# A change to a kernel

A Trainium2 kernel in raw Bass. Each change is traced through the code before it is run; then its result is given, and at the end why.

## The inputs

From the reference program:

~~~python
kernel_name = 'mk_early_fusion_d1_tok_img1024_r4_b3f18a'
~~~

The reference program's inputs, by name, type and shape:

~~~text
x: float32 [32, 3, 224, 224]
txt: float32 [32, 77, 256]
L0_tok_W: float32 [768, 256]
L0_tok_bias: float32 [256]
L0_tok_ln1_g: float32 [768]
L0_tok_ln1_b: float32 [768]
L0_tok_ln2_g: float32 [256]
L0_tok_ln2_b: float32 [256]
L0_attn_w_in: float32 [512, 256]
L0_attn_b_in: float32 [512]
L0_attn_A: float32 [256, 64]
L0_attn_Bm: float32 [256, 64]
L0_attn_Cm: float32 [256, 64]
L0_attn_Dv: float32 [256]
L0_attn_w_out: float32 [256, 256]
L0_attn_b_out: float32 [256]
L0_attn_g_norm: float32 [256]
L0_ffn_w_gate: int32 [768, 256]
L0_ffn_w_up: int32 [768, 256]
L0_ffn_w_down: int32 [256, 768]
~~~

## The kernel

This version passes the check below. Parts that the changes do not touch are left out, as marked.

~~~python
import numpy as np
import concourse.bass as bass
from concourse import mybir
from contextlib import ExitStack
FP32 = mybir.dt.float32
FP16 = mybir.dt.float16
INT32 = mybir.dt.int32
BF16 = mybir.dt.bfloat16
ACT = mybir.ActivationFunctionType
ALU = mybir.AluOpType
B = 32
CH, IMG, PATCH = 3, 224, 16
ROW = IMG // PATCH
NTXT = 77
L = ROW * ROW + NTXT
D, S, HID = 256, 64, 768
DB = D // 128
HB = HID // 128
STEPS = ROW // 2
TOK = B * STEPS
PT = TOK // 2
IMG_GROUPS = ROW
GROUPS = -(-L // ROW)
# ... lines 24 to 26 left out
CHUNKS = 8
DL = 16
CW = DL * B
SLOTS = STEPS * CHUNKS
LAG = 3
NU = 3
KF = CH * PATCH * PATCH // 128
RAWP = CH * B
X_SCALE, B_SCALE = 16.0, 64.0
U_SCALE = X_SCALE * B_SCALE
EPS = 1e-5
RMS_EPS = 1e-6
DEQUANT = 1.0 / 127.0
EXACT = 256.0
# ... lines 41 to 46 stand in the diff
    t[:, C_ID:C_ID + 128] = np.eye(128)
    for a in range(RAWP):
        for c in range(CH):
            t[a, C_AVG + c * B + a % B] = 1.0 / CH
# ... lines 51 to 57 left out
def build(nc, x, txt, W, tok_bias, ln1_g, ln1_b, ln2_g, ln2_b, w_in, b_in, A, Bm, Cm, Dv, w_out, b_out,
# ... lines 59 to 62 left out
    y_scr = nc.dram_tensor("y_scr", [STEPS, 4, DL, 2, DB * B], FP32).ap()
    ctx = ExitStack()
    with ctx:
        def sb(name, shape, dt=FP32):
            return ctx.enter_context(nc.sbuf_tensor(name, shape, dt))
        def sem(name):
            return ctx.enter_context(nc.semaphore(name))
        cst = sb("cst", [128, C_COLS])
# ... lines 71 to 93 left out
        raw_s = sb("raw_s", [RAWP, 7, ROW])
# ... lines 95 to 104 left out
        ln_s = sb("ln_s", [PT, 3, 2])
# ... lines 106 to 113 left out
        yT = sb("yT", [128, STEPS, DB, B])
# ... lines 115 to 131 left out
        P = [ctx.enter_context(nc.psum_tensor(f"P{n}", [128, 512], FP32)) for n in range(3)]
# ... lines 133 to 208 left out
        def setup_vector(dve):
# ... lines 210 to 238 left out
            dve.tensor_tensor(rows[:, 0, :], P[2][0:PT, 0:D], rows[:, 0, :], ALU.add).then_inc(s_row, 1)
# ... lines 240 to 242 left out
            dve.tensor_copy(c_sum, P[2][:, 0:1]).then_inc(s_sum, 1)
# ... lines 244 to 251 left out
        def setup_gpsimd(gp):
            gp.memset(h[:, :, :].rearrange("p c n -> p (c n)").bitcast(INT32), 0).then_inc(s_zero, 1)
            gp.wait_ge(s_half, 1)
            gpsimd_body(gp, -1, **AHEAD)
            gp.memset(stage[:, STAGED:WORDS].bitcast(INT32), 0)
            gp.wait_ge(s_ev, len(turns))
            gp.memset(stage[:, STAGED // 2:STAGED].bitcast(INT32), 0)
        def setup_tensor(pe):
# ... lines 260 to 265 left out
            for f in range(KF):
                mm = pe.matmul(P[2][0:PT, 0:D], b1_rep[:, f, :], tok_w[:, f, :], start=(f == 0), stop=(f == KF - 1))
            mm.then_inc(s_bias, 1)
# ... lines 269 to 275 stand in the diff
                if n == INTS:
                    pe.wait_ge(s_flt, 1)
                for k, src in enumerate(blocks):
                    mm = pe.transpose(P[n % 2][:, k * 128:k * 128 + 128], src, ident)
                mm.then_inc(s_tr, 1)
                if n == INTS:
                    pe.wait_ge(s_rep, 2)
                    pe.wait_ge(s_sum, 1)
                    pe.matmul(P[2][0:1, 0:1], large[:, 1:2], ones[:, 0:1], start=True, stop=True).then_inc(s_large, 1)
        def setup_scalar(sc):
            scalar_body(sc, -1, **AHEAD)
            for n, (blocks, dst, scale) in enumerate(turns):
                sc.wait_ge(s_tr, n + 1)
                sc.activation(dst, P[n % 2][:, 0:128 * len(blocks)], ACT.Copy, scale=scale).then_inc(s_ev, 1)
# ... lines 290 to 292 left out
        raw_small = sem("raw_small")
        raw_rstd = sem("raw_rstd")
# ... lines 295 to 305 left out
        ln_small = sem("ln_small")
        ln_rstd = sem("ln_rstd")
# ... lines 308 to 311 left out
        xf_done = sem("xf_done")
        x_hi_done = sem("x_hi_done")
        x_lo_done = sem("x_lo_done")
        gf_done = sem("gf_done")
# ... lines 316 to 327 left out
        y_wr = sem("y_wr")
        y_ld = sem("y_ld")
# ... lines 330 to 334 left out
        attn_done = sem("attn_done")
# ... lines 336 to 340 left out
        fxT_done = sem("fxT_done")
# ... lines 342 to 347 left out
        act_hi_done = sem("act_hi_done")
        act_lo_done = sem("act_lo_done")
        down_ps = sem("down_ps")
# ... lines 351 to 361 stand in the diff
            return slot % NU
        def bank_user(slot):
            if slot >= NU:
                return slot - NU
            return max(n for n in range(SLOTS) if bank_of(n) == bank_of(slot)) - SLOTS
        def halves(t):
            return t.rearrange("b (t two) d -> two b t d", two=2)
        def sync_body(sp, i, image, ahead, pre, scan, post, down, steps, last_pre=False, last_down=False):
            r, g, s, q, d = i + 1, i, i - 1, i - 2, i - 3
            if ahead:
                sp.wait_ge(norm_even, r * STEPS)
                sp.sem_inc(passed, 1)
                sp.wait_ge(norm_odd, r * STEPS)
                sp.sem_inc(passed, 1)
                sp.dma_start(raw[:, :, :, :], raw_rows(x, r)).then_inc(raw_in, 16)
            if post:
                sp.wait_ge(y_out, (q + 1) * 2)
                sp.sem_inc(passed, 1)
                if due(q * 16):
                    sp.wait_ge(y_ld, q * 16)
                    sp.sem_inc(passed, 1)
                for c4 in range(4):
                    for d2 in range(2):
                        p0 = c4 * 32 + d2
                        sp.dma_start(y_scr[:, c4, :, d2, :],
                                     y_fx[p0:p0 + 2 * STEPS - 1:2, :].rearrange("p (l n) -> p l n", l=DL)).then_inc(y_wr, 16)
                sp.wait_ge(gate_wr, (q + 1) * 16)
                sp.sem_inc(passed, 1)
                if due(q * HB):
                    sp.wait_ge(ffn_u_ps, q * HB)
                    sp.sem_inc(passed, 1)
                sp.dma_start(gate_fx[:, :].rearrange("p (a n) -> p a n", a=2), gate_scr[q]).then_inc(gate_ld, 16)
                sp.wait_ge(y_wr, (q + 1) * 128)
                sp.sem_inc(passed, 1)
                sp.dma_start(yT[:, :, :, :].rearrange("p t k b -> p t (k b)"),
                             y_scr.rearrange("t c l two n -> (c l two) t n")).then_inc(y_ld, 16)
            if pre and not image:
                sp.wait_ge(tok_wr, g * 16)
                sp.sem_inc(passed, 1)
                sp.wait_ge(xa_done, g * 2)
                sp.sem_inc(passed, 1)
                t0 = (g - IMG_GROUPS) * ROW
                if last_pre:
                    for par in range(2):
                        for b in range(B):
                            n = (LAST + 1 - par) // 2
                            sp.dma_start(tok[(b % 16) * STEPS:(b % 16) * STEPS + n, par * 2 + b // 16, :],
                                         txt[b, t0 + par:t0 + par + 2 * n - 1:2, :]).then_inc(txt_in, 16)
                else:
                    src = halves(txt[:, bass.ds(t0, ROW), :])
                    for par in range(2):
                        for hf in range(2):
                            sp.dma_start(tok[:, par * 2 + hf, :], src[par][hf * 16:hf * 16 + 16]).then_inc(txt_in, 16)
            if down:
                for pair in range(2):
                    sp.wait_ge(out_done, d * 2 + pair + 1)
                    sp.sem_inc(passed, 1)
                    for hf in range(2):
                        k = pair * 2 + hf
                        if last_down:
                            n = (LAST + 1 - pair) // 2
                            t0 = d * ROW + pair
                            for b in range(16):
                                sp.dma_start(out[hf * 16 + b, t0:t0 + 2 * n - 1:2, :],
                                             res[b * STEPS:b * STEPS + n, k, :]).then_inc(stored, 16)
# ... lines 427 to 429 left out
            if post:
                if due(q * 64):
                    sp.wait_ge(stored, q * 64)
                    sp.sem_inc(passed, 1)
                sp.wait_ge(tok_wr, (q + 1) * 16)
                sp.sem_inc(passed, 1)
                sp.dma_start(res[:, :, :], tok_scr[q]).then_inc(res_ld, 16)
            if scan and steps > EARLY:
                sp.wait_ge(scan_wr, (s + 1) * 64)
                sp.sem_inc(passed, 1)
                if due(s * SLOTS):
                    sp.wait_ge(driven, s * SLOTS)
                    sp.sem_inc(passed, 1)
                load_diag(sp, EARLY, STEPS, diag_late)
            if pre:
# ... lines 445 to 450 left out
                else:
                    sp.wait_ge(txt_in, (g - IMG_GROUPS + 1) * 64)
                    sp.sem_inc(passed, 1)
                sp.dma_start(tok_scr[g], tok[:, :, :]).then_inc(tok_wr, 16)
                sp.wait_ge(x_hi_done, g + 1)
                sp.sem_inc(passed, 1)
                sp.wait_ge(x_lo_done, g + 1)
                sp.sem_inc(passed, 1)
                if due(g * 256):
                    sp.wait_ge(diag_early, g * 256)
                    sp.sem_inc(passed, 1)
                    sp.wait_ge(diag_late, g * 256)
                    sp.sem_inc(passed, 1)
# ... lines 464 to 468 left out
                sp.sem_inc(passed, 1)
                if scan:
                    sp.wait_ge(driven, s * SLOTS + EARLY * CHUNKS)
                    sp.sem_inc(passed, 1)
                load_diag(sp, 0, EARLY, diag_early)
                sp.wait_ge(gate_done, (g + 1) * 3)
                sp.sem_inc(passed, 1)
                sp.dma_start(gate_scr[g], gate_o[:, :, :, :].rearrange("p a k t -> p a (k t)")).then_inc(gate_wr, 16)
        def load_diag(sp, t0, t1, done):
            for l in range(DL):
                sp.dma_start(x_diag[l * 8:l * 8 + 8, :, l, t0 * B:t1 * B],
                             scan_scr.rearrange("(c l two) r t -> l (two r) c t", c=CHUNKS, two=2)[l][:, :, t0 * B:t1 * B])\
# ... lines 481 to 486 stand in the diff
                    dve.wait_ge(squashed, s * SLOTS + bank_user(slot) + 1)
                dve.tensor_tensor(U[bank_of(slot)][:, :].rearrange("p (l b) -> p l b", b=B),
                                  h[:, c, :].rearrange("p (l b) -> p l b", b=B),
                                  a_col[:, c * DL:c * DL + DL].unsqueeze(2).to_broadcast([128, DL, B]),
                                  ALU.mult).then_inc(grown, 1)
            def raw_patch(w):
                dve.wait_ge(raw_in, (r + 1) * 16)
                dve.bn_stats(raw_st[:, w, :], raw[:, :, w, :]).then_inc(raw_stats, 1)
            def raw_means():
                dve.wait_ge(raw_stats, (r + 1) * ROW)
                dve.sem_inc(passed, 1)
                for w in range(ROW):
# ... lines 499 to 505 stand in the diff
                dve.tensor_tensor(raw_s[:, 2, :], raw_s[:, 1, :], raw_s[:, 1, :], ALU.mult).then_inc(raw_small, 1)
                dve.wait_ge(raw_small, r * 6 + 3)
# ... lines 508 to 514 stand in the diff
                    .then_inc(raw_small, 1)
            def tok_stats(pair):
                n = g * 16 + pair * 8
                dve.wait_ge(tok_ps, g * 2 + pair + 1)
                if pair == 0:
                    if due(g * 16):
                        dve.wait_ge(tok_wr, g * 16)
                for k in range(2):
                    dve.tensor_tensor(tok[:, pair * 2 + k, :], P[2 - pair][0:PT, k * D:k * D + D], rows[:, 0, :], ALU.add)\
                        .then_inc(tok_small, 1)
                for k in range(2):
                    dve.wait_ge(tok_small, n + 1 + k)
                    dve.bn_stats(tok_st[:, pair * 2 + k, :], tok[:, pair * 2 + k, :]).then_inc(tok_small, 1)
                dve.wait_ge(tok_small, n + 4)
                dve.sem_inc(passed, 1)
                for k in range(2):
                    dve.bn_aggr(tok_mv[:, pair * 2 + k, :], tok_st[:, pair * 2 + k, :]).then_inc(tok_small, 1)
                dve.wait_ge(tok_small, n + 6)
                dve.tensor_scalar(tok_s[:, 0, pair * 2:pair * 2 + 2], tok_mv[:, pair * 2:pair * 2 + 2, 1], EPS, None,
                                  ALU.add).then_inc(tok_small, 1)
            def tok_shift(pair):
                dve.wait_ge(tok_rstd, g * 2 + pair + 1)
                dve.scalar_tensor_tensor(tok_s[:, 2, pair * 2:pair * 2 + 2], tok_mv[:, pair * 2:pair * 2 + 2, 0], -1.0,
                                         tok_s[:, 1, pair * 2:pair * 2 + 2], ALU.mult, ALU.mult).then_inc(tok_small, 1)
            def ln_stats():
# ... lines 540 to 552 left out
            def ln_shift():
# ... lines 554 to 556 left out
            def x_low_part():
# ... lines 558 to 562 left out
            def skip_term():
# ... lines 564 to 569 left out
            def silu():
# ... lines 571 to 573 left out
            def attn_bias():
# ... lines 575 to 579 left out
            def res_stats():
# ... lines 581 to 583 left out
            def res_variance():
# ... lines 585 to 589 left out
                dve.tensor_scalar(res_s[:, 0, :], res_mv[:, :, 1], EPS, None, ALU.add).then_inc(res_small, 1)
            def res_shift():
# ... lines 592 to 594 left out
            def ffn_silu(k):
                dve.wait_ge(fth_done, q * HB + k + 1)
                if due(q * HB + k):
                    dve.wait_ge(act_done, q * HB + k)
                dve.scalar_tensor_tensor(fsg[:, :], fth[:, :], 1.0, P[0][:, 0:4 * PT], ALU.add, ALU.mult)\
                    .then_inc(fsg_done, 1)
            def ffn_product(k):
                dve.wait_ge(ffn_u_ps, q * HB + k + 1)
                dve.wait_ge(fsg_done, q * HB + k + 1)
                dve.scalar_tensor_tensor(act[:, k, :], fsg[:, :], ACT_SCALE * 0.5 * DEQUANT * DEQUANT, P[1][:, 0:4 * PT],
                                         ALU.mult, ALU.mult).then_inc(act_done, 1)
            def fx_low_part(j):
                dve.wait_ge(fxT_done, q * 4 + 2 * j + 2)
                dve.tensor_tensor(fx_lo[:, j, :], fxT[:, j, :], fx_hi[:, j, :], ALU.subtract).then_inc(fx_lo_done, 1)
            def finish(pair):
                dve.wait_ge(down_ps, d * 2 + pair + 1)
                dve.scalar_tensor_tensor(res[:, pair * 2:pair * 2 + 2, :],
                                         P[pair][0:PT, :].rearrange("p (k d) -> p k d", k=2), DEQUANT / ACT_SCALE,
                                         res[:, pair * 2:pair * 2 + 2, :], ALU.mult, ALU.add).then_inc(out_done, 1)
            txt_count = ((g - IMG_GROUPS) * 64 + 2 * B * 16 if isinstance(g, int) and g == GROUPS - 1
                         else (g - IMG_GROUPS + 1) * 64)
# ... lines 616 to 668 stand in the diff
                sc.activation(h[:, c, :], U[bank_of(slot)][:, :], ACT.Tanh, scale=1.0 / U_SCALE).then_inc(squashed, 1)
            def y_copy(k):
                sc.wait_ge(y_ps, q + 1)
                if due(q * 128):
                    sc.wait_ge(y_wr, q * 128)
                sc.activation(y_sb[:, :, k, :], Y[k][:, :].rearrange("p (l b) -> p l b", b=B), ACT.Copy).then_inc(y_out, 1)
            def normalise(t):
                w = 2 * t
                sc.wait_ge(raw_small, (r + 1) * 6)
                sc.activation(rawn[:, w, :].rearrange("p (y x) -> p y x", x=PATCH), raw[:, :, w, :], ACT.Identity, scale=raw_s[:, 5, w:w + 1],
                              bias=raw_s[:, 6, w:w + 1]).then_inc(norm_even, 1)
            def xT_copy(n):
                hf, par, t0, nt = turn_part(n)
                sc.wait_ge(turned_ps, g * 8 + n + 1)
                sc.activation(
                    xT[:, hf * CH:hf * CH + CH, par, :].rearrange("p c (b t) -> p t c b", t=STEPS)[:, t0:t0 + nt],
                    P[turn_bank(n)][:, 0:nt * RAWP].rearrange("p (t c b) -> p t c b", c=CH, b=B),
                    ACT.Copy).then_inc(xT_done, 1)
            def tok_normalise(pair):
                sc.wait_ge(tok_small, g * 16 + pair * 8 + 8)
                for k in range(pair * 2, pair * 2 + 2):
                    sc.activation(tok[:, k, :], tok[:, k, :], ACT.Identity, scale=tok_s[:, 1, k:k + 1],
                                  bias=tok_s[:, 2, k:k + 1]).then_inc(tok_norm, 1)
            def ln_apply():
                sc.wait_ge(ln_small, (g + 1) * 6)
                for k in range(2):
                    sc.activation(xa[:, k, :], tok[:, k, :], ACT.Identity, scale=ln_s[:, 1, k:k + 1],
                                  bias=ln_s[:, 2, k:k + 1]).then_inc(xa_done, 1)
            def xaT_copy():
# ... lines 698 to 702 left out
            def x_copy():
# ... lines 704 to 708 left out
                for k in range(DB):
                    sc.activation(xf[:, k, :].rearrange("p (t b) -> p t b", b=B), bank_in_step_order(k),
                                  ACT.Identity, bias=cols[:, k:k + 1]).then_inc(xf_done, 1)
                sc.wait_ge(xf_done, (g + 1) * 2)
# ... lines 713 to 715 left out
            def gate_copy():
                sc.wait_ge(proj_ps, g * 2 + 2)
                for k in range(DB):
                    sc.activation(gf[:, k, :].rearrange("p (t b) -> p t b", b=B), bank_in_step_order(k),
                                  ACT.Identity, bias=cols[:, 2 + k:3 + k]).then_inc(gf_done, 1)
                sc.wait_ge(gf_done, (g + 1) * 2)
                sc.activation(gth[:, :, :], gf[:, :, :], ACT.Tanh, scale=0.5).then_inc(gth_done, 1)
            def fx_apply(k):
                sc.wait_ge(res_small, (q + 1) * 10)
                sc.activation(fx[:, k, :], res[:, k, :], ACT.Identity, scale=res_s[:, 1, k:k + 1],
                              bias=res_s[:, 2, k:k + 1]).then_inc(fx_done, 1)
            def fxT_copy(j):
                sc.wait_ge(fx_ps, q * 2 + j + 1)
                sc.activation(fxT[:, j, :], P[2 * j][:, 0:4 * PT], ACT.Copy).then_inc(fxT_done, 1)
                sc.activation(fx_hi[:, j, :], P[2 * j][:, 0:4 * PT], ACT.Copy).then_inc(fxT_done, 1)
            def ffn_tanh(k):
                sc.wait_ge(ffn_g_ps, q * HB + k + 1)
                if due(q * HB + k):
                    sc.wait_ge(fsg_done, q * HB + k)
                sc.activation(fth[:, :], P[0][:, 0:4 * PT], ACT.Tanh, scale=0.5 * DEQUANT).then_inc(fth_done, 1)
            def act_high_part(k):
                sc.wait_ge(act_done, q * HB + k + 1)
                sc.activation(act_hi[:, k, :], act[:, k, :], ACT.Copy).then_inc(act_hi_done, 1)
            for slot in range(SLOTS):
# ... lines 740 to 771 stand in the diff
            def rsqrt(dst, src, parts, n):
                return gp.tensor_tensor(dst, src, half_th[0:parts, :].to_broadcast([parts, n]), ALU.pow)
            if post:
                gp.wait_ge(y_ld, (q + 1) * 16)
                gp.wait_ge(gate_ld, (q + 1) * 16)
                y = yT[:, :, :, :].rearrange("p t k b -> p k t b")
                gp.tensor_tensor(y, y, gate_i[:, 0, :, :].rearrange("p k (t b) -> p k t b", b=B), ALU.add).then_inc(z_sum, 1)
                gp.wait_ge(z_sum, q + 1)
                if due(q):
                    gp.wait_ge(attn_ps, q)
                gp.tensor_tensor(zT[:, :, :].rearrange("p k (b t) -> p k t b", t=STEPS),
                                 y, gate_i[:, 1, :, :].rearrange("p k (t b) -> p k t b", b=B), ALU.mult).then_inc(z_done, 1)
            if post:
                gp.wait_ge(res_ld, (q + 1) * 16)
                gp.wait_ge(attn_done, q + 1)
                both = res[:, :, :].rearrange("p (a k) d -> p a (k d)", a=2)
                gp.tensor_tensor(both, both, attn[:, :, :].rearrange("p k d -> p (k d)").unsqueeze(1)
# ... lines 789 to 797 stand in the diff
                    gp.wait_ge(raw_small, r * 6 + 6)
                    gp.sem_inc(passed, 1)
                gp.tensor_scalar(rawn[:, w, :].rearrange("p (y x) -> p y x", x=PATCH), raw[:, :, w, :],
                                 raw_s[:, 5, w:w + 1], raw_s[:, 6, w:w + 1], ALU.mult, ALU.add).then_inc(norm_odd, 1)
            def act_low_part(k):
                gp.wait_ge(act_hi_done, q * HB + k + 1)
                gp.tensor_tensor(act_lo[:, k, :], act[:, k, :], act_hi[:, k, :], ALU.subtract).then_inc(act_lo_done, 1)
            def token_tiles(pair):
                two = tok[:, pair * 2:pair * 2 + 2, :]
                gp.wait_ge(tok_norm, g * 4 + pair * 2 + 2)
                gp.tensor_tensor(two, two, rows[:, 1, :].unsqueeze(1).to_broadcast([PT, 2, D]), ALU.mult)\
                    .then_inc(tok_g, 1)
                gp.wait_ge(tok_g, g * 2 + pair + 1)
                gp.tensor_tensor(two, two, rows[:, 2, :].unsqueeze(1).to_broadcast([PT, 2, D]), ALU.add)\
                    .then_inc(tok_done, 1)
            def token_rstd(pair):
                gp.wait_ge(tok_small, g * 16 + pair * 8 + 7)
                rsqrt(tok_s[:, 1, pair * 2:pair * 2 + 2], tok_s[:, 0, pair * 2:pair * 2 + 2], PT, 2).then_inc(tok_rstd, 1)
            if pre and image:
# ... lines 817 to 824 stand in the diff
            if pre and image:
                token_rstd(1)
                token_tiles(1)
# ... lines 828 to 835 stand in the diff
        def turn_bank(n):
            return (2, 1, 0)[n % 3]
        def whole_part(w):
# ... lines 839 to 844 stand in the diff
                if slot == 0:
                    pe.wait_ge(diag_early, (s + 1) * 256)
                if slot == EARLY * CHUNKS:
                    pe.wait_ge(diag_late, (s + 1) * 256)
# ... lines 849 to 855 stand in the diff
                    if due((s - 1) * 2 + c // 4 + 1):
                        pe.wait_ge(y_out, (s - 1) * 2 + c // 4 + 1)
# ... lines 858 to 873 stand in the diff
                if par == 0:
                    pe.wait_ge(norm_even, g * STEPS + t0 + nt)
                else:
                    pe.wait_ge(norm_odd, g * STEPS + t0 + nt)
                if n == 0 and due(g * 2):
                    pe.wait_ge(gf_done, g * 2)
                if n == 1:
                    if down:
                        pe.wait_ge(out_done, d * 2 + 2)
                    elif due(g * 16 - 6):
                        pe.wait_ge(tok_small, g * 16 - 6)
                if n >= 3:
                    pe.wait_ge(xT_done, g * 8 + n - 2)
                for k in range(nt):
                    w = 2 * (t0 + k) + par
                    mm = pe.transpose(P[turn_bank(n)][:, k * RAWP:k * RAWP + RAWP], rawn[:, w, hf * 128:hf * 128 + 128],
                                      cst[0:RAWP, C_ID:C_ID + RAWP])
                mm.then_inc(turned_ps, 1)
# ... lines 892 to 899 stand in the diff
                                   start=(f == 0), stop=(f == KF - 1))
                if f0 == KF - 2 and k % 2:
# ... lines 902 to 910 stand in the diff
                        mm = pe.transpose(P[2][:, (j * 2 + k) * PT:(j * 2 + k + 1) * PT], xa[:, k, j * 128:j * 128 + 128],
                                          cst[0:PT, C_ID:C_ID + PT])
                mm.then_inc(xa_ps, 1)
# ... lines 914 to 921 stand in the diff
                                   start=(j == 0), stop=(j == DB - 1))
                if k == DB - 1:
                    mm.then_inc(proj_ps, 1)
            def attend(k):
                pe.wait_ge(z_done, q + 1)
                if pre and image:
                    pe.wait_ge(xT_done, g * 8 + 6)
                elif down:
                    pe.wait_ge(out_done, d * 2 + 1)
                for j in range(DB):
                    mm = pe.matmul(P[0][0:PT, k * D:k * D + D], zT[:, j, k * PT:k * PT + PT], out_w[:, j, :],
                                   start=(j == 0), stop=(j == DB - 1))
                if k == 1:
                    mm.then_inc(attn_ps, 1)
            def turn_fx(j):
# ... lines 937 to 945 stand in the diff
                                      cst[0:PT, C_ID:C_ID + PT])
                mm.then_inc(fx_ps, 1)
            def ffn(k, which):
                if k == 0 and which == 0:
                    pe.wait_ge(fxT_done, (q + 1) * 4)
# ... lines 951 to 956 left out
                if k > 0 and which == 0:
                    pe.wait_ge(fsg_done, q * HB + k)
                if k > 0 and which == 1:
                    pe.wait_ge(act_done, q * HB + k)
# ... lines 961 to 971 left out
            def shrink(k, f0):
                if k == 0 and f0 == 0:
                    pe.wait_ge(act_lo_done, (d + 1) * HB)
                bank = P[k // 2][0:PT, (k % 2) * D:(k % 2) * D + D]
                for f in range(f0, f0 + 3):
                    if general:
                        mm = pe.matmul(bank, act[:, f, k * PT:k * PT + PT], down_w[:, f, :],
                                       start=(f == 0), stop=(f == HB - 1))
                    else:
                        half = whole_part(down_w[:, f, :])
                        pe.matmul(bank, act_hi[:, f, k * PT:k * PT + PT], half, start=(f == 0), stop=False)
                        mm = pe.matmul(bank, act_lo[:, f, k * PT:k * PT + PT], half, start=False, stop=(f == HB - 1))
                if f0 and k % 2:
                    mm.then_inc(down_ps, 1)
            for slot in range(SLOTS):
# ... lines 987 to 1022 stand in the diff
        HEAD = [dict(IMAGE, scan=False, post=False, down=False), dict(IMAGE, post=False, down=False),
                dict(IMAGE, down=False)]
        LAST_IMAGE = dict(IMAGE, ahead=False)
        TAIL = [dict(TEXT, pre=False, steps=LAST_STEPS), dict(TEXT, pre=False, scan=False),
                dict(TEXT, pre=False, scan=False, post=False)]
# ... lines 1028 to 1038 left out
        def sync_bodies(sp):
# ... lines 1040 to 1049 left out
            sp.wait_ge(stored, (GROUPS - 1) * 64 + 64 * 16)
# ... lines 1051 to 1108 left out
~~~

## The check

Each version is built for the chip and then run in the instruction-level simulator with its race detector on. The run must end, and the outputs must be finite and agree with the reference within bounds. A version can fail by a data race, a semaphore race, a deadlock, NaN or inf, wrong values, a read of memory that it has not written, or a refusal by the build. The simulator fills memory that was never written with NaN and refuses most reads of bytes that still belong to an earlier tile.

## Change 1, to the kernel above

~~~diff
--- before.py
+++ after.py
@@ -41,6 +41,8 @@
 ACT_SCALE = 2.0 ** -6
 C_ID, C_AVG, C_HI, C_LO, C_D0, C_D1, C_READ = 0, 128, 224, 225, 226, 227, 228
 C_COLS = C_READ + STEPS * 32
+def span(first, end):
+    return tuple(range(first, end))
 def constant_table():
     t = np.zeros((128, C_COLS), np.float32)
     p = np.arange(128)
@@ -269,7 +271,7 @@
             pe.wait_ge(s_row, 1)
             pe.matmul(P[2][:, 0:1], c_dup, ones[:, 0:1], start=True, stop=True).then_inc(s_csum, 1)
             for n, (blocks, _, _) in enumerate(turns):
-                if n == 1:
+                if n == 0:
                     pe.wait_ge(raw_small, 5)
                 if n >= 2:
                     pe.wait_ge(s_ev, n - 1)
@@ -351,11 +353,33 @@
         out_done = sem("out_done")
         stored = sem("stored")
         passed = sem("passed")
-        FFN_GATE, FFN_UP = (32, 34, 36, 39, 43, 48), (33, 35, 37, 42, 45, 50)
-        FFN_TANH, FFN_HIGH = (33, 35, 37, 40, 44, 49), (37, 39, 41, 45, 50, 53)
-        FFN_SILU, FFN_PRODUCT = (35, 37, 39, 42, 46, 51), (36, 38, 40, 43, 47, 52)
-        EMBED = (18, 19, 20, 21, 22, 23, 24, 25, 26, 27, 30, 31)
-        NORMALISE = (31, 32, 34, 43, 46, 51, 52)
+        PLANS = {
+            True: dict(
+                shrink=span(1, 9), turn=span(9, 17), attend=(17, 18), average=(23, 26),
+                embed=(19, 20, 21, 22, 23, 24, 25, 26, 27, 28, 29, 32), turn_fx=(30, 31),
+                ffn_gate=(35, 38, 42, 45, 48, 50), ffn_up=(37, 39, 43, 46, 49, 51),
+                turn_xa=(39,), project=(41, 41, 44, 47),
+                finish=(7, 11), raw_patch=span(8, 8 + ROW), raw_means=(22,), raw_deviation=(25,), raw_variance=(28,),
+                attn_bias=(21,), res_stats=(26,), res_variance=(27,), res_shift=(30,), fx_low_part=(33, 34),
+                tok_stats=(28, 35), tok_shift=(31, 39), ln_stats=(37,), ln_shift=(40,), raw_shift=(43,),
+                x_low_part=(45,), skip_term=(46,), silu=(53,),
+                ffn_silu=(38, 41, 45, 48, 51, 53), ffn_product=(40, 42, 46, 49, 52, 54),
+                y_copy=(2, 3), xT_copy=span(10, 18), fx_apply=(28, 28, 29, 29), fxT_copy=(31, 32),
+                tok_normalise=(30, 39), ln_apply=(38,), xaT_copy=(40,), x_copy=(42,), gate_copy=(50,),
+                ffn_tanh=(36, 39, 43, 46, 49, 51), act_high_part=(41, 43, 47, 50, 53, 55),
+                normalise=(43, 44, 46, 47, 50, 53, 54)),
+            False: dict(
+                shrink=span(1, 9), attend=(15, 17), turn_fx=(30, 31),
+                ffn_gate=(35, 38, 41, 44, 47, 50), ffn_up=(36, 39, 42, 45, 48, 51),
+                turn_xa=(16,), project=(18, 19, 33, 34),
+                finish=(7, 11), attn_bias=(20,), res_stats=(26,), res_variance=(27,), res_shift=(30,),
+                fx_low_part=(34, 35), ln_stats=(12,), ln_shift=(16,), x_low_part=(24,), skip_term=(25,), silu=(39,),
+                ffn_silu=(38, 41, 44, 47, 50, 53), ffn_product=(39, 42, 45, 48, 51, 54),
+                y_copy=(2, 3), fx_apply=(28, 28, 29, 29), fxT_copy=(31, 32),
+                ln_apply=(15,), xaT_copy=(17,), x_copy=(20,), gate_copy=(35,),
+                ffn_tanh=(36, 39, 42, 45, 48, 51), act_high_part=(41, 44, 47, 50, 53, 55))}
+        def parts_at(plan, name, slot):
+            return [n for n, at in enumerate(plan.get(name, ())) if at == slot]
         def due(count):
             return not (isinstance(count, int) and count <= 0)
         def bank_of(slot):
@@ -481,6 +505,7 @@
                     .then_inc(done, 16)
         def vector_body(dve, i, image, ahead, pre, scan, post, down, steps):
             r, g, s, q, d = i + 1, i, i - 1, i - 2, i - 3
+            plan = PLANS[image]
             def grow(slot):
                 t, c = divmod(slot, CHUNKS)
                 if due(s * SLOTS + bank_user(slot) + 1):
@@ -499,7 +524,7 @@
                     dve.bn_aggr(raw_mv[:, w, :], raw_st[:, w, :]).then_inc(raw_aggr, 1)
             def raw_deviation():
                 dve.wait_ge(avg_ps, r * 2 + 1)
-                dve.tensor_copy(raw_s[:, 0, :], P[1][0:RAWP, 0:ROW]).then_inc(raw_small, 1)
+                dve.tensor_copy(raw_s[:, 0, :], P[0][0:RAWP, 0:ROW]).then_inc(raw_small, 1)
                 dve.wait_ge(raw_small, r * 6 + 1)
                 dve.tensor_tensor(raw_s[:, 1, :], raw_mv[:, :, 0], raw_s[:, 0, :], ALU.subtract).then_inc(raw_small, 1)
                 dve.wait_ge(raw_small, r * 6 + 2)
@@ -508,7 +533,7 @@
                 dve.tensor_tensor(raw_s[:, 3, :], raw_mv[:, :, 1], raw_s[:, 2, :], ALU.add).then_inc(raw_small, 1)
             def raw_variance():
                 dve.wait_ge(avg_ps, r * 2 + 2)
-                dve.tensor_scalar(raw_s[:, 4, :], P[1][0:RAWP, 0:ROW], EPS, None, ALU.add).then_inc(raw_small, 1)
+                dve.tensor_scalar(raw_s[:, 4, :], P[0][0:RAWP, 0:ROW], EPS, None, ALU.add).then_inc(raw_small, 1)
             def raw_shift():
                 dve.wait_ge(raw_rstd, r + 1)
                 dve.scalar_tensor_tensor(raw_s[:, 6, :], raw_s[:, 0, :], -1.0, raw_s[:, 5, :], ALU.mult, ALU.mult)\
@@ -616,53 +641,55 @@
             for slot in range(SLOTS):
                 if scan and slot < steps * CHUNKS:
                     grow(slot)
-                if down and slot in (6, 10):
-                    finish((6, 10).index(slot))
+                if down:
+                    for k in parts_at(plan, "finish", slot):
+                        finish(k)
                 if ahead:
-                    if 6 <= slot < 6 + ROW:
-                        raw_patch(slot - 6)
-                    if slot == 20:
+                    for k in parts_at(plan, "raw_patch", slot):
+                        raw_patch(k)
+                    for k in parts_at(plan, "raw_means", slot):
                         raw_means()
-                    if slot == 22:
+                    for k in parts_at(plan, "raw_deviation", slot):
                         raw_deviation()
-                    if slot == 24:
+                    for k in parts_at(plan, "raw_variance", slot):
                         raw_variance()
-                    if slot == 28:
+                    for k in parts_at(plan, "raw_shift", slot):
                         raw_shift()
                 if post:
-                    if slot == 19:
+                    for k in parts_at(plan, "attn_bias", slot):
                         attn_bias()
-                    if slot == 24:
+                    for k in parts_at(plan, "res_stats", slot):
                         res_stats()
-                    if slot == 25:
+                    for k in parts_at(plan, "res_variance", slot):
                         res_variance()
-                    if slot == 27:
+                    for k in parts_at(plan, "res_shift", slot):
                         res_shift()
-                    if slot in (31, 32):
-                        fx_low_part(slot - 31)
+                    for k in parts_at(plan, "fx_low_part", slot):
+                        fx_low_part(k)
                 if pre and image:
-                    if slot in (26, 33):
-                        tok_stats((26, 33).index(slot))
-                    if slot in (29, 36):
-                        tok_shift((29, 36).index(slot))
+                    for k in parts_at(plan, "tok_stats", slot):
+                        tok_stats(k)
+                    for k in parts_at(plan, "tok_shift", slot):
+                        tok_shift(k)
                 if pre:
-                    if slot == 34:
+                    for k in parts_at(plan, "ln_stats", slot):
                         ln_stats()
-                    if slot == 37:
+                    for k in parts_at(plan, "ln_shift", slot):
                         ln_shift()
-                    if slot == 44:
+                    for k in parts_at(plan, "x_low_part", slot):
                         x_low_part()
-                    if slot == 45:
+                    for k in parts_at(plan, "skip_term", slot):
                         skip_term()
-                    if slot == 50:
+                    for k in parts_at(plan, "silu", slot):
                         silu()
                 if post:
-                    if slot in FFN_SILU:
-                        ffn_silu(FFN_SILU.index(slot))
-                    if slot in FFN_PRODUCT:
-                        ffn_product(FFN_PRODUCT.index(slot))
+                    for k in parts_at(plan, "ffn_silu", slot):
+                        ffn_silu(k)
+                    for k in parts_at(plan, "ffn_product", slot):
+                        ffn_product(k)
         def scalar_body(sc, i, image, ahead, pre, scan, post, down, steps):
             r, g, s, q, d = i + 1, i, i - 1, i - 2, i - 3
+            plan = PLANS[image]
             def squash(slot):
                 t, c = divmod(slot, CHUNKS)
                 sc.wait_ge(driven, s * SLOTS + slot + 1)
@@ -740,32 +767,32 @@
                 if scan and slot < steps * CHUNKS:
                     squash(slot)
                 if post:
-                    if slot < 2:
-                        y_copy(slot)
-                    if slot in (26, 27):
-                        fx_apply(2 * (slot - 26))
-                        fx_apply(2 * (slot - 26) + 1)
-                    if slot in (29, 30):
-                        fxT_copy(slot - 29)
-                    if slot in FFN_TANH:
-                        ffn_tanh(FFN_TANH.index(slot))
-                    if slot in FFN_HIGH:
-                        act_high_part(FFN_HIGH.index(slot))
+                    for k in parts_at(plan, "y_copy", slot):
+                        y_copy(k)
+                    for k in parts_at(plan, "fx_apply", slot):
+                        fx_apply(k)
+                    for k in parts_at(plan, "fxT_copy", slot):
+                        fxT_copy(k)
+                    for k in parts_at(plan, "ffn_tanh", slot):
+                        ffn_tanh(k)
+                    for k in parts_at(plan, "act_high_part", slot):
+                        act_high_part(k)
                 if pre and image:
-                    if 9 <= slot < 17:
-                        xT_copy(slot - 9)
-                    if slot in (28, 38):
-                        tok_normalise((28, 38).index(slot))
-                if ahead and slot in NORMALISE:
-                    normalise(NORMALISE.index(slot))
+                    for k in parts_at(plan, "xT_copy", slot):
+                        xT_copy(k)
+                    for k in parts_at(plan, "tok_normalise", slot):
+                        tok_normalise(k)
+                if ahead:
+                    for k in parts_at(plan, "normalise", slot):
+                        normalise(k)
                 if pre:
-                    if slot == 36:
+                    for k in parts_at(plan, "ln_apply", slot):
                         ln_apply()
-                    if slot == 39:
+                    for k in parts_at(plan, "xaT_copy", slot):
                         xaT_copy()
-                    if slot == 42:
+                    for k in parts_at(plan, "x_copy", slot):
                         x_copy()
-                    if slot == 48:
+                    for k in parts_at(plan, "gate_copy", slot):
                         gate_copy()
         def gpsimd_body(gp, i, image, ahead, pre, scan, post, down, steps):
             r, g, s, q, d = i + 1, i, i - 1, i - 2, i - 3
@@ -789,9 +816,6 @@
                                  .to_broadcast([PT, 2, 2 * D]), ALU.add).then_inc(res_done, 1)
                 gp.wait_ge(res_small, q * 10 + 9)
                 rsqrt(res_s[:, 1, :], res_s[:, 0, :], PT, 4).then_inc(res_rstd, 1)
-            if ahead:
-                gp.wait_ge(raw_small, r * 6 + 5)
-                rsqrt(raw_s[:, 5, :], raw_s[:, 4, :], RAWP, ROW).then_inc(raw_rstd, 1)
             def normalise(t):
                 w = 2 * t + 1
                 if t == 0:
@@ -817,8 +841,8 @@
                 token_rstd(0)
                 token_tiles(0)
             if ahead:
-                for t in range(3):
-                    normalise(t)
+                gp.wait_ge(raw_small, r * 6 + 5)
+                rsqrt(raw_s[:, 5, :], raw_s[:, 4, :], RAWP, ROW).then_inc(raw_rstd, 1)
             if pre:
                 gp.wait_ge(ln_small, g * 6 + 5)
                 rsqrt(ln_s[:, 1, :], ln_s[:, 0, :], PT, 2).then_inc(ln_rstd, 1)
@@ -828,8 +852,10 @@
             for k in range(HB):
                 if post:
                     act_low_part(k)
-                if ahead and k < STEPS - 3:
-                    normalise(k + 3)
+                if ahead:
+                    normalise(k)
+            if ahead:
+                normalise(HB)
         def turn_part(n):
             hf, par, late = n // 4, (n // 2) % 2, n % 2
             return hf, par, 4 * late, 3 if late else 4
@@ -839,6 +865,7 @@
             return w.bitcast(BF16)[:, 1::2]
         def tensor_body(pe, i, image, ahead, pre, scan, post, down, steps, general):
             r, g, s, q, d = i + 1, i, i - 1, i - 2, i - 3
+            plan = PLANS[image]
             slots = steps * CHUNKS
             def drive(slot):
                 t, c = divmod(slot, CHUNKS)
@@ -849,7 +876,7 @@
                 pe.wait_ge(grown, s * SLOTS + slot + 1)
                 pe.matmul(U[bank_of(slot)][:, :], b_st[:, c, :], x_diag[:, c, :, t * B:t * B + B],
                           start=False, stop=True, skip_group_check=True).then_inc(driven, 1)
-            def read(slot):
+            def read(slot, s, steps):
                 t, c = divmod(slot, CHUNKS)
                 pe.wait_ge(squashed, s * SLOTS + slot + 1)
                 if t == 0 and c % 4 == 0:
@@ -858,16 +885,18 @@
                 q4 = (c % 4) * 32
                 mm = pe.matmul(Y[c // 4][q4:q4 + 32, :], read_st[:, t, :], h[:, c, :],
                                start=(t == 0), stop=(t == steps - 1), skip_group_check=True)
-                if slot == slots - 1:
+                if slot == steps * CHUNKS - 1:
                     mm.then_inc(y_ps, 1)
             def average(which):
                 if which == 0:
                     pe.wait_ge(raw_aggr, (r + 1) * ROW)
+                    if post:
+                        pe.wait_ge(attn_done, q + 1)
                     src = raw_mv[:, :, 0]
                 else:
                     pe.wait_ge(raw_small, r * 6 + 4)
                     src = raw_s[:, 3, :]
-                pe.matmul(P[1][0:RAWP, 0:ROW], cst[0:RAWP, C_AVG:C_AVG + RAWP], src, start=True, stop=True)\
+                pe.matmul(P[0][0:RAWP, 0:ROW], cst[0:RAWP, C_AVG:C_AVG + RAWP], src, start=True, stop=True)\
                     .then_inc(avg_ps, 1)
             def turn(n):
                 hf, par, t0, nt = turn_part(n)
@@ -892,8 +921,6 @@
             def embed(k, f0):
                 if f0 == 0 and k == 0:
                     pe.wait_ge(xT_done, (g + 1) * 8)
-                if f0 == 0 and k == 2 and ahead:
-                    pe.wait_ge(raw_small, r * 6 + 5)
                 for f in range(f0, f0 + 2):
                     mm = pe.matmul(P[2 - k // 2][0:PT, (k % 2) * D:(k % 2) * D + D],
                                    xT[:, f, k // 2, (k % 2) * PT:(k % 2) * PT + PT], tok_w[:, f, :],
@@ -902,9 +929,11 @@
                     mm.then_inc(tok_ps, 1)
             def turn_xa():
                 pe.wait_ge(xa_done, (g + 1) * 2)
-                if post:
+                if not image:
+                    pe.wait_ge(gf_done, g * 2)
+                elif post:
                     pe.wait_ge(fxT_done, (q + 1) * 4)
-                elif image:
+                else:
                     pe.wait_ge(tok_small, g * 16 + 2)
                 for j in range(DB):
                     for k in range(2):
@@ -914,8 +943,10 @@
             def project(part, k):
                 if part == 0:
                     pe.wait_ge(xaT_done, g + 1)
+                elif image:
+                    pe.wait_ge(xf_done, (g + 1) * 2)
                 else:
-                    pe.wait_ge(xf_done, (g + 1) * 2)
+                    pe.wait_ge(fxT_done, (q + 1) * 4)
                 e0 = (part * DB + k) * 128
                 for j in range(DB):
                     mm = pe.matmul(P[2][:, k * TOK:k * TOK + TOK], in_w[:, j, e0:e0 + 128], xaT[:, j, :],
@@ -937,9 +968,13 @@
                 pe.wait_ge(fx_done, (q + 1) * 4)
                 if j == 0:
                     pe.wait_ge(attn_done, q + 1)
+                    if ahead:
+                        pe.wait_ge(raw_small, r * 6 + 5)
                 elif pre and image:
                     pe.wait_ge(tok_small, g * 16 + 2)
-                elif pre or i == GROUPS:
+                elif pre:
+                    pe.wait_ge(xf_done, (g + 1) * 2)
+                elif i == GROUPS:
                     pe.wait_ge(gf_done, g * 2)
                 for k in range(4):
                     mm = pe.transpose(P[2 * j][:, k * PT:k * PT + PT], fx[:, k, j * 128:j * 128 + 128],
@@ -987,36 +1022,39 @@
                 if scan and slot < slots:
                     drive(slot)
                     if slot >= LAG:
-                        read(slot - LAG)
-                if down and slot < 8:
-                    shrink(slot // 2, 3 * (slot % 2))
+                        read(slot - LAG, s, steps)
+                    elif slot < 2 and due(s):
+                        for late in ((SLOTS - LAG, SLOTS - LAG + 1), (SLOTS - 1,))[slot]:
+                            read(late, s - 1, STEPS)
+                if down:
+                    for k in parts_at(plan, "shrink", slot):
+                        shrink(k // 2, 3 * (k % 2))
                 if pre and image:
-                    if 8 <= slot < 16:
-                        turn(slot - 8)
-                    if slot in EMBED:
-                        n = EMBED.index(slot)
-                        embed(n // 3, 2 * (n % 3))
-                if ahead and slot in (20, 22):
-                    average((20, 22).index(slot))
+                    for k in parts_at(plan, "turn", slot):
+                        turn(k)
+                    for k in parts_at(plan, "embed", slot):
+                        embed(k // 3, 2 * (k % 3))
                 if post:
-                    if slot in (16, 17):
-                        attend(slot - 16)
-                    if slot in (28, 29):
-                        turn_fx(slot - 28)
-                    if slot in FFN_GATE:
-                        ffn(FFN_GATE.index(slot), 0)
-                    if slot in FFN_UP:
-                        ffn(FFN_UP.index(slot), 1)
+                    for k in parts_at(plan, "attend", slot):
+                        attend(k)
+                if ahead:
+                    for k in parts_at(plan, "average", slot):
+                        average(k)
+                if post:
+                    for k in parts_at(plan, "turn_fx", slot):
+                        turn_fx(k)
+                    for k in parts_at(plan, "ffn_gate", slot):
+                        ffn(k, 0)
+                    for k in parts_at(plan, "ffn_up", slot):
+                        ffn(k, 1)
                 if pre:
-                    if slot == 38:
+                    for k in parts_at(plan, "turn_xa", slot):
                         turn_xa()
-                    if slot in (40, 41):
-                        project(0, slot - 40)
-                    if slot in (46, 47):
-                        project(1, slot - 46)
-                if scan and slot == slots - 1:
+                    for k in parts_at(plan, "project", slot):
+                        project(k // DB, k % DB)
+                if scan and steps < STEPS and slot == slots - 1:
                     for late in range(slots - LAG, slots):
-                        read(late)
+                        read(late, s, steps)
         IMAGE = dict(image=True, ahead=True, pre=True, scan=True, post=True, down=True, steps=STEPS)
         TEXT = dict(IMAGE, image=False, ahead=False)
         AHEAD = dict(IMAGE, pre=False, scan=False, post=False, down=False)
~~~

### Trace

1. The hunks in order:
- `span` is a new helper.
- Set-up: the `raw_small, 5` wait moves from turn n=1 to n=0 (banks P[0]/P[1]).
- `PLANS` replaces the slot constants, with one plan for image bodies and one for text bodies; `parts_at` looks up parts.
- `vector_body`: `raw_deviation` and `raw_variance` read P[0] instead of P[1], and its parts are dispatched by plan.
- `scalar_body`: dispatched by plan, and `y_copy` moves to slots 2, 3.
- `gpsimd_body`: the raw rsqrt moves behind `token_tiles(0)`, and all seven odd `normalise` calls move to the end.
- `tensor_body`: `read` gains `s, steps`; `average` uses P[0] with an `attn_done` wait; `embed` loses a wait; `turn_xa`, `project` and `turn_fx` get new waits; the last LAG reads move into slots 0 and 1 of the next body.

2. Set-up wait. The averages now use P[0], and turn n=0 transposes into `P[n % 2]` = P[0]. Is the read in `raw_variance` finished by then? It is the fifth `raw_small` increment, and n=0 now waits for 5. Can the earlier wait hang? The scalar engine runs `scalar_body(sc, -1)` first, whose `normalise` waits for `raw_small` 6, before any `s_ev`. So `s_ev` already lay behind those increments. The rest of the vector set-up is not printed.

3. Average on P[0] in image bodies. Earlier P[0] users in a body include shrink, finish, turns 2 and 5, and attend.
- Attend runs at 17, 18, and `attn_bias` at 21 clears it; `average(0)` at 23 waits `attn_done, q + 1` when `post`.
- Without post, turn 5 is covered by the `xT_done, (g + 1) * 8` wait of `embed` at slot 19.
- `average(1)` waits `r * 6 + 4`, the end of `raw_deviation`.
- `turn_fx(0)` waits `r * 6 + 5`, after the variance read.
- For a body without post, the next body's turns wait `norm_even`/`norm_odd`, which follow `raw_small` 6, hence `raw_rstd`, hence `raw_small` 5.

The `embed` wait removed for P[1] protected a reader that is no longer there. This closes.

4. Late reads. SLOTS = 56 and LAG = 3, so slots 53, 54, 55 (c = 5, 6, 7) are read in slots 0 and 1 of the next body. Could `squash(5)` overwrite `h[:, 5]` first? It waits for `driven` from `drive(5)`, issued after those reads. The Trainium skill (TensorE page) states that MATMULs start and complete in program order, so the reads are over. `y_ps` rises in slot 1; `y_copy(0)` at slot 2 waits `q + 1`, with q = s − 1. `read(0)`, which restarts Y[0], waits `y_out` at slot 3. The short tail body keeps its own final reads through `steps < STEPS`. Closed.

5. Image-body waits between queues, where one engine waits on a later slot of another.
- Scalar 28 (`fx_apply`) waits for `res_shift` in vector slot 30; `grow(30)` needs only `squash(27)`.
- Scalar 30 (`tok_normalise`) waits for `tok_shift` at 31; `grow(31)` needs `squash(28)`.
- Scalar 38 (`ln_apply`) waits for `ln_shift` at 40; `grow(40)` needs `squash(37)`.
- Tensor 39 (`ffn_up` 1) waits for `ffn_product(0)` at 40, with its inputs ready from tensor 37 and vector 38.
- Tensor 51 (`ffn_up` 5) waits for product 4 at 52; `grow(52)` needs `squash(49)`.

GpSimd in an image body goes res rsqrt (vector 27), token 0 (28 to 31), raw rsqrt (28), ln rsqrt (37), token 1 (35 and 39). `raw_shift` at 43 comes after all of that. No cycle appears.

6. Text bodies: PSUM first. `turn_xa` moves to slot 16 and writes P[2]; it waits `gf_done, g * 2`, the previous body's gate copy. `project` part 0 runs at 18, 19, and `x_copy` at 20. `turn_fx(1)` reuses P[2] at 31 after `xf_done, (g + 1) * 2`. Part 1 at 33, 34 waits `fxT_done`. The bank handover is ordered.

7. Text bodies: the layer-norm chain. The text plan says `ln_stats=(12,), ln_shift=(16,)`, `attn_bias=(20,)`, `res_variance=(27,)`. Is the reciprocal root that `ln_shift` needs available by vector slot 16? It comes from GpSimd: `gp.wait_ge(ln_small, g * 6 + 5)`, then `rsqrt(ln_s[:, 1, :], ...).then_inc(ln_rstd, 1)`. The GpSimd body in program order, with `post` true, is:
- z sum and product;
- `gp.wait_ge(attn_done, q + 1)` and the res add;
- `gp.wait_ge(res_small, q * 10 + 9)` and `res_rstd`;
- only then the `ln_rstd` lines.

The diff moves the raw rsqrt but leaves `ln_rstd` behind the residual work.

8. By hand for the first text body, i = 14, g = 14, q = 12, `post` and `pre` true. GpSimd reaches `attn_done >= 13`. That increment comes from `attn_bias`, vector slot 20. The next wait, `res_small >= 129`, is met only by `res_variance`, vector slot 27. The vector queue, in slot order, reaches `ln_shift` at slot 16. Its lines 554 to 556 are left out. Even so, `ln_apply` reads `ln_s[:, 1, ...]` after only `ln_small, (g + 1) * 6`, so the sixth increment has to carry the wait on `ln_rstd`, as `tok_shift` carries `tok_rstd`. The needed value is g + 1 = 15, while GpSimd has issued 14.

9. Could another instruction free it? `ln_rstd` has one incrementing line in the GpSimd body, and all of that body is printed. The vector engine cannot pass its own wait, since the Trainium skill calls its queue strict FIFO. So vector 16 waits on GpSimd, and GpSimd waits on vector 20 and 27. The tensor engine also stops at `turn_xa` in slot 16, for `xa_done`, before `attend(1)` at 17. In the old plan `ln_shift` stood at 37, behind `res_variance` at 25, so the same GpSimd order was harmless.

10. Forecast. Image bodies trace through, with P[0] averages and late reads ordered. The first text body with post closes a circle between the vector queue at slot 16 and GpSimd's residual waits on every schedule, independent of timing. No race or wrong value was found before it, so a hang is expected.

Verdict before the run: it deadlocks (chance of passing: 4 in 100).

### Result

The version deadlocked.

~~~text
DeadlockException: Deadlock detected!
simulate(): machine quiescent with 9 timeline(s) still parked — deadlock:
  Core 0: DVE waits for PL, PL waits for DVE.
  The program has branches, so an instruction said to be still to come may never run.
  Core 0: DVE is stuck at I-2710 (TensorScalarPtr, kernel.py:580): ln_rstd (Sem134) is 14 and must be >= 15. PL I-5364 (TensorTensor, kernel.py:800) would add 1, but comes 4 instructions after I-5352, where PL is stuck; 1 more instruction would add to it.
  Core 0: PL is stuck at I-5352 (TensorTensor, kernel.py:815): attn_done (Sem162) is 12 and must be >= 13. DVE I-2731 (TensorTensor, kernel.py:603) would add 1, but comes 10 instructions after I-2710, where DVE is stuck; 3 more instructions would add to it.
  Core 0: SP is stuck at I-949 (EventSemaphore, just after kernel.py:478): x_hi_done (Sem140) is 14 and must be >= 15. ACT I-4528 (Activation, kernel.py:742) would add 1, but comes 20 instructions after I-4487, where ACT is stuck; 1 more instruction would add to it.
  Core 0: ACT is stuck at I-4487 (Activation, kernel.py:722): ln_small (Sem133) is 89 and must be >= 90. DVE I-2677 (BNStats, kernel.py:570) adds 1 on each pass of its loop, and DVE is stuck in that loop at I-2710; 11 more instructions would add to it.
  Cor
~~~

## Trying a fix

Steps 7 to 9 found it: DVE at I-2710, with `ln_rstd` 14 of 15, is the text body's `ln_shift` at slot 16; PL at I-5352, with `attn_done` 12 of 13, needs slot 20. The text root must precede the residual waits; ACT and SP follow.

~~~diff
--- before.py
+++ after.py
@@ -809,4 +809,7 @@
                 gp.tensor_tensor(zT[:, :, :].rearrange("p k (b t) -> p k t b", t=STEPS),
                                  y, gate_i[:, 1, :, :].rearrange("p k (t b) -> p k t b", b=B), ALU.mult).then_inc(z_done, 1)
+            if pre and not image:
+                gp.wait_ge(ln_small, g * 6 + 5)
+                rsqrt(ln_s[:, 1, :], ln_s[:, 0, :], PT, 2).then_inc(ln_rstd, 1)
             if post:
                 gp.wait_ge(res_ld, (q + 1) * 16)
@@ -844,5 +847,5 @@
                 gp.wait_ge(raw_small, r * 6 + 5)
                 rsqrt(raw_s[:, 5, :], raw_s[:, 4, :], RAWP, ROW).then_inc(raw_rstd, 1)
-            if pre:
+            if pre and image:
                 gp.wait_ge(ln_small, g * 6 + 5)
                 rsqrt(ln_s[:, 1, :], ln_s[:, 0, :], PT, 2).then_inc(ln_rstd, 1)
~~~

In text bodies the root now needs only `ln_stats` at slot 12, so `ln_shift`, `ln_apply`, `turn_xa`, `attend(1)` and `attn_bias` can follow. Each body still adds one to `ln_rstd`. Overwriting `ln_s` is likely safe: the text load waits `xa_done, g * 2`, and `ln_stats` likely waits for that load. Image order is unchanged. The main risk is a later text-body fault, hidden by the hang, at waits that are left out. Chance of passing: 75 in 100.

The patched version passed the check.

The run confirms that the circle is gone and all bodies end with right outputs; the patched version was not run on a chip. The patch cures the fault; in text bodies the residual add gives up its place before the root. "Needs only `ln_stats`" is false: the `y_ld`, `gate_ld` and, where due, `attn_ps` waits still precede it. "Each body still adds one" holds only with `pre`. The body of `ln_shift` is left out, but the message places I-2710 in it: `kernel.py:580`, less the 25 lines that the diff adds above, is line 555, one of the lines 554 to 556.

## Why change 1 failed

An engine's queue runs in order, so an increment is out of reach while an earlier wait in that queue is unmet. The code's queue order and the message show it. The Trainium skill calls the VectorE and GpSimdE queues strict FIFO, so a chip would hang too (not run). Before the change, `attn_bias` at 19 and `res_variance` at 25 stood ahead of `ln_shift` at 37.

The trace in hindsight. The trace's forecast was right. Steps 7 and 8 decided it: the GpSimd order, then `attn_done >= 13` against an `ln_rstd` that needs 15. Step 8 could not see the left-out body of `ln_shift` and inferred its `ln_rstd` wait from what `ln_apply` waits for; the message shows a vector instruction stopped on that count. Its second wait, `res_small >= 129`, recounts as 12 * 10 + 9 = 129, but the machine stopped earlier, at `attn_done`. Step 5's list lacks two such waits, which close no circle: tensor 10 (`turn` 1) waits, when `down`, for `finish` 1 at vector 11, and `grow(11)` needs only `squash(8)`; tensor 50 (`ffn_gate` 5) waits for `ffn_silu` 4 at vector 51, and `grow(51)` needs only `squash(48)`. Step 2 leaves the unprinted vector set-up open; the failing run got past set-up and the image bodies, and the patched version ran to the end.

To carry over. When a part moves earlier in one engine's slot plan, list the other engine's in-order waits that stand before the increment it needs, and check that none is met only by what follows the part in the first engine's queue, directly or through a third engine.
